# A change to a kernel

A Trainium2 kernel in raw Bass. Each change is traced through the code before it is run; then its result is given, and at the end why.

## The inputs

From the reference program:

~~~python
kernel_name = 'mk_prb_d2_jaxref_r4_bc7f5e'
~~~

The reference program's inputs, by name, type and shape:

~~~text
L0_attn_x: float32 [16, 512, 256]
L0_attn_Wq: float32 [256, 1024]
L0_attn_Wk: float32 [256, 256]
L0_attn_Wv: float32 [256, 256]
L0_attn_Wo: float32 [1024, 256]
L0_attn_polarity_direction: float32 [16]
L0_attn_gtp_gamma: float32 [16]
L0_ffn_g1: float32 [256]
L0_ffn_w_qkv: float32 [256, 768]
L0_ffn_w_o: float32 [256, 256]
L0_ffn_g2: float32 [256]
L0_ffn_w_router: float32 [256, 8]
L0_ffn_w1: float32 [8, 256, 512]
L0_ffn_w2: float32 [8, 512, 256]
L1_attn_w_qkv: float32 [768, 256]
L1_attn_w_out: float32 [256, 256]
L1_attn_b_out: float32 [256]
L1_ffn_W_r: float32 [256, 256]
L1_ffn_W_k: float32 [256, 256]
L1_ffn_W_v: float32 [256, 256]
L1_ffn_mu_r: float32 [256]
L1_ffn_mu_k: float32 [256]
~~~

## The kernel

This version passes the check below. Parts that the changes do not touch are left out, as marked.

~~~python
from contextlib import ExitStack
import concourse.bass as bass
from concourse import mybir
F32 = mybir.dt.float32
BF16 = mybir.dt.bfloat16
F16 = mybir.dt.float16
I32 = mybir.dt.int32
U32 = mybir.dt.uint32
ALU = mybir.AluOpType
ACT = mybir.ActivationFunctionType
AX = mybir.AxisListType
P = 128
B, T, D = 16, 512, 256
NT = T // P
# ... lines 15 to 27 left out
def wait(eng, sem, n):
    if n > 0:
        eng.wait_ge(sem, n)
def experts(nc, a, x1_d, xf_d, gt_d, list_d, K, L):
    ctx = ExitStack()
    with ctx:
# ... lines 34 to 57 left out
        before = sb("before", [P, P], F32)
# ... lines 59 to 108 left out
        with nc.Block() as block:
# ... lines 110 to 274 left out
            def _(pe):
                def choose(e, first, last):
# ... lines 277 to 281 left out
                    for k in range(first, last):
# ... lines 283 to 285 left out
                    if last == COLS:
# ... lines 287 to 329 left out
            def _(act):
                def copy_table(e):
# ... lines 332 to 334 left out
                    nc.scalar.copy(table[0:HIGH, e % 2, :], bank[e % 2][0:HIGH, 0:2 * LOW]).then_inc(table_copied, 1)
                for e in range(AHEAD):
                    copy_table(e)
                for e in range(E):
                    act.wait_ge(xeT_ready, e + 1)
                    for c in range(NC):
                        nc.scalar.copy(xeT[:, c, :], bank[2 + c][:, 0:CAP]).then_inc(xeT_copied, 1)
# ... lines 342 to 354 left out
class Ring:
# ... lines 356 to 364 left out
    def full(self, key, last):
        self.total += 1
        self.order[key] = self.total
        last.then_inc(self.ready, 1)
# ... lines 369 to 377 left out
def layer0(nc, a, x1_d, xf_d, gt_d, bias_d, K):
    ctx = ExitStack()
    with ctx:
# ... lines 381 to 390 left out
        PAIRS, BEATS = 8, 32
# ... lines 392 to 398 left out
        G4, PT = bank[0:4], bank[4:6]
        w0 = sb("w0", [P, NC, 1536], F32)
        w_qkv = sb("w_qkv", [P, NC, 3 * D], F32)
        w_o = sb("w_o", [P, 2, D], F32)
        cos, sin, cos0, sin0 = (sb(n, [P, T], F32) for n in ("cos", "sin", "cos0", "sin0"))
        g1c = sb("g1c", [P, NC], F32)
        g2b = sb("g2b", [P, D], F32)
        w_r = sb("w_r", [P, NC, E], F32)
        mask_b = sb("mask_b", [P, P], BF16)
        mask = sb("mask", [P, T], F32)
        bias = sb("bias", [P, 2, 2, T], F32)
        prob_wo = sb("prob_wo", [P, 2 * (P + 2 * P + 3 * P + 4 * P)], F32)
        prob = [prob_wo[:, P * qt * (qt + 1):P * (qt + 1) * (qt + 2)].rearrange("p (i k) -> p i k", i=2) for qt in range(NT)]
        wo0 = prob_wo[:, 0:8 * D].rearrange("p (g n) -> p g n", g=8)
        qs, ks = sb("qs", [P, HS, T], BF16), sb("ks", [P, HS, T], BF16)
        qT, kT = sb("qT", [P, PAIRS, T], F32), sb("kT", [P, HKV, T], F32)
        v0 = sb("v0", [P, NT, HKV, DH], F32)
        vpad = sb("vpad", [P, NT, HS, 32], F32)
# ... lines 417 to 423 stand in the diff
        xnT = sb("xnT", [P, NC, T], F32)
        projT = sb("projT", [P, NC, T], F32)
        arena = sb("arena", [P, 4, T], F32)
        work = [arena, bias[:, :, :, :].rearrange("p a b q -> p (a b) q")]
        parts_all = sb("parts", [P, 12 * T], BF16)
        parts = [parts_all[:, 3 * T * k:3 * T * (k + 1)].rearrange("p (n q) -> p n q", n=3) for k in range(4)]
        xr = parts_all[:, 0:2 * NT * D].bitcast(F32).rearrange("p (t d) -> p t d", t=NT)
        dump = projT[:, :, :].rearrange("p c (t d) -> p (c t) d", d=D)
        dump2 = xnT[:, :, :].rearrange("p c (t d) -> p (c t) d", d=D)
        max_parts = sb("max_parts", [P, 2, P], BF16)
        max_rest = sb("max_rest", [P, 2, H], F32)
        neg_max = sb("neg_max", [P, 2 * UNITS], F32)
        recip = sb("recip", [P, T // 32], F32)
        blocks = sb("blocks", [P, T], F32)
        dense = sb("dense", [P, T], F32)
        neg_max_g, sums_g, recip_g = (sb(n, [P, UNITS], F32) for n in ("neg_max_g", "sums_g", "recip_g"))
        stats = sb("stats", [P, NT, 6], F32)
        moments = sb("moments", [P, NT, 2], F32)
# ... lines 442 to 451 left out
        ramp, ramp_pos, decay_at = (pts_all[:, T * k:T * (k + 1)] for k in range(3))
        FAR = 1e9
        def bias_of(h):
            return qT[:, h, :] if h < PAIRS else outT[:, h - PAIRS, :]
# ... lines 456 to 461 left out
        s.g_scores, s.g_max, s.g_exp, s.g_recip, s.g_scaled, s.g_scaled_v, s.g_turned, s.g_copied_v, s.g_copied_a, s.g_pv, s.g_out = (
# ... lines 463 to 469 left out
        s.turned_g = sem("rotated_g")
        s.placed = [sem(f"placed{m}") for m in range(5)]
        s.first = [[sem(f"first_{side}_{part}") for part in "hm"] for side in "qk"]
        s.rot_ready, s.high_done, s.rest_ready, s.mid_done, s.low_done, s.stacked = (
            sem(n) for n in ("rot_ready", "high_done", "rest_ready", "mid_done", "low_done", "stacked"))
        s.xp_ready, s.ssq2, s.mean_sq2, s.pow2, s.xf_ready, s.xf_stored = (sem(n) for n in ("xp_ready", "ssq2", "mean_sq2", "pow2", "xf_ready", "xf_stored"))
        s.exp8, s.link, s.router, s.gt_stored, s.x1_stored = (sem(n) for n in ("exp8", "link", "router", "gt_stored", "x1_stored"))
        lo, hi = K.sem_range(numbers)
        def at(u):
            return u // UNITS, u % UNITS // (NT * H), u // H % NT, u % H
        def scaled_on_pool(p, i):
            return i == 0 or p % NT > 1
        def scaled(b, p, i):
            qt = p % NT
            if scaled_on_pool(p, i):
                return s.g_scaled, 6 * (PAIRS * b + p // NT) + (1, 2, 3, 5)[qt] + i
            return s.g_scaled_v, 2 * (PAIRS * b + p // NT) + qt + 1
        def there(c):
# ... lines 488 to 493 stand in the diff
                sp.wait_ge(s.setup, 1)
                sp.dma_start(w_o[:, :, :], a["w_o"]).then_inc(s.loaded, 16)
                sp.dma_start(w_qkv[:, :, :], a["w_qkv"].rearrange("(c p) n -> p c n", p=P)).then_inc(s.loaded, 16)
                sp.dma_start(w0[:, :, 256:1280], a["Wq"].rearrange("(c p) n -> p c n", p=P)).then_inc(s.loaded, 16)
                sp.dma_start(w0[:, :, 0:256], a["Wk"].rearrange("(c p) n -> p c n", p=P)).then_inc(s.loaded, 16)
                sp.dma_start(w0[:, :, 1280:1536], a["Wv"].rearrange("(c p) n -> p c n", p=P)).then_inc(s.loaded, 16)
                sp.dma_start(cos[:, :], a["cos_c"]).then_inc(s.loaded, 16)
                sp.dma_start(sin[:, :], a["sin_c"]).then_inc(s.loaded, 16)
                sp.dma_start(cos0[:, :], a["cos_0"]).then_inc(s.loaded, 16)
                sp.dma_start(sin0[:, :], a["sin_0"]).then_inc(s.loaded, 16)
                sp.dma_start(w_r[:, :, :], a["w_router"].rearrange("(c p) n -> p c n", p=P)).then_inc(s.loaded, 16)
                sp.dma_start(g1c[:, :], a["g1"].rearrange("(c p) -> p c", p=P), allow_slow_non_contiguous=True).then_inc(s.loaded, 16)
                sp.dma_start(g2b[:, :], a["g2"].partition_broadcast(P)).then_inc(s.loaded, 16)
                sp.dma_start(gamma[:, :], a["gamma"].partition_broadcast(P)).then_inc(s.pol_loaded, 16)
                sp.dma_start(pol[:, :], a["pol"].partition_broadcast(P)).then_inc(s.pol_loaded, 16)
                sp.wait_ge(s.loaded, 16 * 12)
            @block.gpsimd
            def _(pool):
# ... lines 512 to 543 left out
        with nc.Block() as block:
            @block.tensor
            def _(pe):
# ... lines 547 to 571 left out
                def values_of(q):
# ... lines 573 to 576 left out
                    if q % QUADS == 0:
                        wait(pe, s.g_out, PAIRS * b)
# ... lines 579 to 606 left out
                        pe.wait_ge(s.exp_ready, UNITS * (b + 1))
                    pe.wait_ge(*scaled(b, p, i))
                    wait(pe, (s.g_copied_v, s.g_copied_a)[i], BEATS * b + p)
                    for j in range(qt + 1):
                        m = nc.tensor.transpose(PT[i][:, j * P:(j + 1) * P], prob[qt][:, i, j * P:(j + 1) * P], ident[:, :])
                    m.then_inc(s.g_turned, 1)
                def values_g(b, g, k):
                    done = BEATS * b + 4 * g + 2 * k + 2
                    pe.wait_ge(s.g_copied_v, done)
                    pe.wait_ge(s.g_copied_a, done)
                    if k == 0:
                        wait(pe, s.g_out, PAIRS * b + g)
                        if g == 0:
                            pe.wait_ge(s.out_turned, 4 * (b + 1))
                            for half in range(2):
                                pe.wait_ge(*W.emptied(("v0", b, half)))
                    last = 2 * k + 1
                    for j in range(last + 1):
# ... lines 625 to 631 stand in the diff
                    if d == 0:
                        if m == 0 and e == 0:
                            for half in range(NC):
                                pe.wait_ge(*W.emptied(("xnT", b, half)))
                        if k == 1:
                            wait(pe, s.g_max, UNITS * b)
                        _, free, n = W.take(key, k)
                        wait(pe, free, n)
                    ins = nc.tensor.matmul(W.bank(key)[:, :], w0[:, d, (2 * m + e) * P:(2 * m + e + 1) * P], xnT[:, d, :], start=d == 0, stop=d == NC - 1)
                    if d == NC - 1:
                        W.full(key, ins)
                def fill_v0(b, t, k):
                    key = ("v0", b, t // 2)
                    if t % 2 == 0:
                        _, free, n = W.take(key, k)
                        wait(pe, free, n)
                    for d in range(NC):
                        ins = nc.tensor.matmul(W.bank(key)[:, (t % 2) * D:(t % 2 + 1) * D], xnT[:, d, t * P:(t + 1) * P], w0[:, d, 1280:1536],
# ... lines 650 to 652 left out
                def fill_wo(b, t, part, k):
                    key = ("wo", b, t // 2)
                    if t % 2 == 0 and part == 0:
                        pe.wait_ge(s.wo_loaded, 16 * (b + 1))
                        pe.wait_ge(s.g_out, PAIRS * (b + 1))
# ... lines 658 to 733 left out
                for n in range(FIRST, LAST):
                    f, r = n // FRAME, n % FRAME
                    c = f + 1
                    if there(f):
                        if r < 64:
                            scores(UNITS * f + r)
                        if r % 4 == 3 and 7 <= r < 64:
                            turn(QUADS * f + (r - 7) // 4)
                        if 11 <= r < 64:
                            turned_scores(UNITS * f + r - 11)
                        for u in TAIL.get(r, ()):
                            turned_scores(UNITS * f + u)
                        if r % 4 == 0 and 16 <= r <= 64:
                            values_of(QUADS * f + (r - 16) // 4)
                        if r == 64:
                            turn(QUADS * f + 15)
                        if r in (67, 69, 71):
                            values_of(QUADS * f + 13 + (r - 67) // 2)
                        if r in (64, 66):
                            scores_g(f, (r - 64) // 2)
                        if r >= 68 and r % 4 == 0:
                            scores_g(f, (r - 64) // 2)
# ... lines 756 to 768 stand in the diff
                        if r in (47, 49, 51, 53, 54, 55, 57, 58):
                            j = (47, 49, 51, 53, 54, 55, 57, 58).index(r)
                            fill_wo(f - 1, 2 + j // 4, j % 4, 0)
                        if r == 52:
                            fill_gT(f - 1, 1)
                    if there(f):
                        if r in (1, 2):
                            fill_proj0(f, 0, 0, r - 1, 0)
                        if r in (3, 5):
                            fill_proj0(f, 0, 1, (r - 3) // 2, 1)
                        if r in (6, 7):
                            fill_proj0(f, 1, 0, r - 6, 0)
                        if r in (9, 10):
                            fill_proj0(f, 1, 1, r - 9, 1)
                        if r in (11, 13):
                            fill_proj0(f, 2, 0, (r - 11) // 2, 0)
                        if r in (14, 15):
                            fill_proj0(f, 2, 1, r - 14, 1)
# ... lines 787 to 824 left out
            def _(dve):
# ... lines 826 to 830 left out
                def make_bias(first, last):
                    for h in range(first, last):
# ... lines 833 to 835 left out
                    for h in range(first, last):
                        d = bias_of(h)
                        dve.wait_ge(s.bias_made, first + last)
# ... lines 839 to 846 left out
                    g, qt = divmod(p, NT)
                    v, w = UNITS * b + 2 * p + i, (qt + 1) * P
                    k = v % UNITS
                    dve.wait_ge(s.g_scores, v + 1)
                    if qt == 0 and i == 0:
                        dve.wait_ge(s.bias_loaded[g % 2], 16 * (4 * b + g // 2 + 1))
                        if g == 0 and b > 0:
                            dve.wait_ge(s.w_ready, W.count(("wo", b - 1, 1)))
                    wait(dve, s.g_turned, v - 7)
                    nc.vector.tensor_tensor_reduce(prob[qt][:, i, :], G4[v % 4][:, 0:w], bias[:, g % 2, i, T - w:T], -1.0 / ROOT, 3.0e38,
                                                   ALU.add, ALU.min, neg_max_g[:, k:k + 1]).then_inc(s.g_max, 1)
                def reciprocal_g(b, p):
                    k = 2 * p
                    dve.wait_ge(s.g_exp, UNITS * b + 2 * p + 2)
                    nc.vector.reciprocal(recip_g[:, k:k + 2], sums_g[:, k:k + 2]).then_inc(s.g_recip, 1)
                    if not scaled_on_pool(p, 1):
                        dve.wait_ge(s.g_recip, BEATS * b + p + 1)
                        v = prob[p % NT][:, 1, :]
                        nc.vector.tensor_scalar(v, v, recip_g[:, k + 1:k + 2], None, ALU.mult).then_inc(s.g_scaled_v, 1)
# ... lines 866 to 876 stand in the diff
                    w = work[(1, 0, 1, 1, 0)[m]]
                    if e == 0:
                        if m == 0 and b > 0:
                            dve.wait_ge(s.g_max, UNITS * b)
                        if m == 1:
                            dve.wait_ge(s.low_done, 4 * (b + 1))
                            wait(dve, s.placed[4], 64 * b)
                        if m == 2:
                            dve.wait_ge(s.placed[0], 128 * (b + 1))
                        if m == 3:
                            dve.wait_ge(s.placed[2], 64 * (b + 1))
                        if m == 4:
                            if there(b + 1):
                                dve.wait_ge(s.low_done, 4 * (b + 2))
                            else:
                                dve.wait_ge(s.placed[1], 64 * (b + 1))
                    dve.wait_ge(s.w_ready, W.count(key))
                    nc.vector.tensor_tensor(w[:, e, :], W.bank(key)[:, :], cos0[:, :], ALU.mult)
                    nc.vector.tensor_tensor(w[:, 3 - e, :], W.bank(key)[:, :], sin0[:, :], ALU.mult).then_inc(W.emptied(key)[0], 1)
                def products(c, k):
                    key = ("qk", c, k)
                    a2, e = divmod(k, 2)
                    if k == 0 and c > 0:
                        dve.wait_ge(s.placed[1], 64 * c)
                    if k == 2:
                        dve.wait_ge(s.low_done, 4 * c + 2)
                    dve.wait_ge(s.w_ready, W.count(key))
                    nc.vector.tensor_tensor(arena[:, e, :], W.bank(key)[:, :], cos[:, :], ALU.mult)
                    nc.vector.tensor_tensor(arena[:, 3 - e, :], W.bank(key)[:, :], sin[:, :], ALU.mult).then_inc(W.emptied(key)[0], 1)
                def turn_out(b, g):
                    dve.wait_ge(s.pv_ready, QUADS * b + NT * (g + 1))
                    wait(dve, s.scaled, 4 * b + g)
                    nc.vector.transpose(blocks[:, :], OT[:, :]).then_inc(s.out_turned, 1)
                    dve.wait_ge(s.out_turned, 4 * b + g + 1)
                    nc.vector.reciprocal(recip[:, :], blocks[:, DS::32]).then_inc(s.inverted, 1)
# ... lines 912 to 926 left out
                def statistics(c, t):
                    if t == 0:
                        dve.wait_ge(s.x_loaded, 16 * (c + 1))
                    nc.vector.bn_stats(stats[:, t, :], x[:, t, :]).then_inc(s.ln, 1)
# ... lines 931 to 937 left out
                def centre(c, t):
                    if t == 0:
                        dve.wait_ge(s.pow_ln, c + 1)
                        if c > 1:
                            dve.wait_ge(s.xf_stored, 16 * (c - 1))
                            for half in range(NC):
                                dve.wait_ge(s.w_ready, W.count(("xfT", c - 2, half)))
                    nc.vector.tensor_scalar(xn[c % 2][:, t, :], x[:, t, :], moments[:, t, 0:1], rstd[:, t:t + 1], ALU.subtract, ALU.mult).then_inc(s.ln, 1)
# ... lines 946 to 995 left out
                for n in range(FIRST, LAST):
# ... lines 997 to 1007 left out
                    if there(f - 1):
                        if r == 1:
                            reciprocal_g(f - 1, 31)
                        if r in (1, 3, 5):
                            copy_g(f - 1, 29 + (r - 1) // 2)
                        if r == 28:
                            add_wo(f - 1, 0)
                        if r == 59:
                            add_wo(f - 1, 1)
                        if r in (24, 26, 32, 37, 41, 48):
                            router(f - 1, 1 + (24, 26, 32, 37, 41, 48).index(r))
                        if r == 53:
                            copy_gT(f - 1)
                    if there(f):
                        if r in (3, 6):
                            rope(f, 0, (r - 3) // 3)
                        if r in (8, 11):
                            rope(f, 1, (r - 8) // 3)
                        if r in (14, 16):
                            rope(f, 2, (r - 14) // 2)
                        if r in (42, 45):
# ... lines 1029 to 1036 stand in the diff
                            turn_back(f, (r - 52) // 26)
                        if r in (94, 102):
                            add_out(f, (r - 94) // 8)
                        if r == 104:
                            dve.wait_ge(s.ssq2, NT * (f + 1))
                            nc.vector.tensor_scalar(mean_sq2[:, :], ssq2[:, :], 1.0 / D, RMS_EPS, ALU.mult, ALU.add).then_inc(s.mean_sq2, 1)
                        if 107 <= r < 111:
                            scale_rms2(f, r - 107)
                        if r == 119:
                            router(f, 0)
                    if there(c):
                        if r == 17:
                            dve.wait_ge(s.ssq, NT * (c + 1))
                            nc.vector.tensor_scalar(mean_sq[:, :], ssq[:, :], 1.0 / D, RMS_EPS, ALU.mult, ALU.add).then_inc(s.mean_sq, 1)
                        if 20 <= r < 24:
# ... lines 1052 to 1059 stand in the diff
                        variance(0)
# ... lines 1061 to 1072 stand in the diff
                        if r == 40:
                            make_bias(6, 12)
                        if r == 67:
                            make_bias(12, 16)
            @block.scalar
            def _(act):
                def decays(first, last):
                    for h in range(first, last):
                        nc.scalar.activation(bias_of(h), decay_at, ACT.Exp, scale=gamma[:, h:h + 1]).then_inc(s.decayed, 1)
                def keep(first, last):
                    for g in range(first, last):
                        tile = qT[:, 2 * g:2 * g + 2, :] if g < PAIRS // 2 else outT[:, 2 * g - PAIRS:2 * g - PAIRS + 2, :]
                        act.wait_ge(s.bias_made, 12 * (g // 3 + 1) if g < 6 else 2 * HQ)
                        nc.scalar.dma_start(bias_d[g], tile.rearrange("p i k -> p (i k)")).then_inc(s.bias_kept, 16)
                def place(q):
                    b, g, qt, _ = at(q * H)
                    act.wait_ge(s.max_turned, q + 1)
                    nc.scalar.copy(qs[96:128, g * H:(g + 1) * H, qt * P:(qt + 1) * P],
                                   MAXT[96:128, 0:P // 2].bitcast(BF16).unsqueeze(1).to_broadcast([32, H, P])).then_inc(s.max_placed, 1)
                def exponentials(u):
                    b, g, qt, i = at(u)
                    q, w = u // H, qt + 1
                    act.wait_ge(s.t_ready, u + 1)
                    wait(act, s.pv_ready, q - 1)
                    if u == 0:
                        act.wait_ge(s.bias_made, 2 * HQ)
                    if u % UNITS == 0:
                        wait(act, s.g_pv, 2 * PAIRS * b)
                    nc.scalar.activation(pts[:, q % 2, i, 0:w, :], TB[u % 2][:, 0:w * P].rearrange("p (j q) -> p j q", j=w),
                                         ACT.Exp, scale=DS ** -0.5).then_inc(s.exp_ready, 1)
                def exponentials_g(b, p, i):
                    qt = p % NT
                    v, k = UNITS * b + 2 * p + i, 2 * p + i
                    act.wait_ge(s.g_max, v + 1)
                    wait(act, s.g_recip, BEATS * (b - 1) + p + 1)
                    nc.scalar.activation(prob[qt][:, i, :], prob[qt][:, i, :], ACT.Exp, bias=neg_max_g[:, k:k + 1], scale=-1.0,
                                         accum_out=sums_g[:, k:k + 1]).then_inc(s.g_exp, 1)
# ... lines 1110 to 1120 stand in the diff
                    if b > 0:
                        act.wait_ge(s.w_ready, W.count(("wo", b - 1, 1)))
                    else:
                        act.wait_ge(s.bias_kept, 16 * PAIRS)
                    nc.scalar.copy(outT[:, g, :], OT[:, :]).then_inc(s.g_out, 1)
                def squares(c, t):
                    act.wait_ge(s.ln, LN_STEPS * c + 2 * NT + 2 + t)
                    if t == 0 and c > 0:
                        act.wait_ge(s.mean_sq, c)
                        act.wait_ge(s.w_ready, W.count(("v", c - 1, 1)))
                    nc.scalar.activation(dump[:, t, :], xn[c % 2][:, t, :], ACT.Square, accum_out=ssq[:, t:t + 1]).then_inc(s.ssq, 1)
                def squares2(b, half):
                    act.wait_ge(*W.emptied(("out", b, half)))
                    if half == 0:
                        act.wait_ge(s.w_ready, W.count(("rope", b, 4, 1)))
                        wait(act, s.mean_sq2, b)
                    for t in (2 * half, 2 * half + 1):
                        nc.scalar.activation(dump2[:, t, :], xn[b % 2][:, t, :], ACT.Square, accum_out=ssq2[:, t:t + 1]).then_inc(s.ssq2, 1)
                def copy_xrT(c, half):
# ... lines 1140 to 1143 left out
                def copy_xnT(c, half):
# ... lines 1145 to 1148 left out
                    nc.scalar.copy(xnT[:, half, :], W.bank(key)[:, :]).then_inc(W.emptied(key)[0], 1)
                def copy_xfT(b, half):
# ... lines 1151 to 1153 left out
                    nc.scalar.copy(xnT[:, half, :], W.bank(key)[:, :]).then_inc(W.emptied(key)[0], 1)
                def high(c, k):
                    act.wait_ge(s.rot_ready, 4 * c + k + 1)
                    if k == 0:
                        for half in range(NC):
                            act.wait_ge(s.w_ready, W.count(("xrT", c, half)))
                        wait(act, s.stacked, 16 * STACKS * c)
                    nc.scalar.copy(parts[k][:, 0, :], arena[:, k % 2, :]).then_inc(s.high_done, 1)
                def mid(c, k):
                    act.wait_ge(s.rest_ready, 4 * c + k + 1)
                    nc.scalar.copy(parts[k][:, 1, :], arena[:, 2 + k % 2, :]).then_inc(s.mid_done, 1)
                def copy_v0(b, half):
                    key = ("v0", b, half)
                    act.wait_ge(s.w_ready, W.count(key))
                    wait(act, s.g_pv, 2 * PAIRS * b)
                    nc.scalar.copy(v0[:, 2 * half:2 * half + 2, :, :], W.bank(key)[:, :].rearrange("p (t k d) -> p t k d", t=2, k=HKV)).then_inc(W.emptied(key)[0], 1)
                def copy_v(c, half):
# ... lines 1171 to 1173 left out
                    nc.scalar.copy(vpad[:, 2 * half:2 * half + 2, :, 0:DS],
# ... lines 1175 to 1180 left out
                for n in range(FIRST, LAST):
# ... lines 1182 to 1193 left out
                            exponentials_g(f, (r - 65) // 2, (r - 65) % 2)
                        if r >= 72 and r % 2 == 0:
                            copy_g(f, (r - 72) // 2)
                        if r >= 80 and r % 8 == 0:
                            copy_out_g(f, (r - 80) // 8)
                    if there(f - 1):
                        if r == 0:
                            exponentials_g(f - 1, 31, 1)
                        if r in (0, 2, 4, 6):
                            copy_g(f - 1, 28 + r // 2)
                        if r in (0, 8):
                            copy_out_g(f - 1, 6 + r // 8)
                    if there(c):
                        if 2 <= r < 6:
                            squares(c, r - 2)
                        if r in (26, 30):
                            copy_xrT(c, (r - 26) // 4)
                        if r in (43, 44):
# ... lines 1212 to 1219 stand in the diff
                            copy_v(c, (r - 106) // 4)
                        if r in (122, 124):
                            copy_xnT(c, (r - 122) // 2)
                    if there(f):
                        if r in (70, 74):
                            copy_v0(f, (r - 70) // 4)
                        if r in (95, 103):
                            squares2(f, (r - 95) // 8)
                        if r in (113, 115):
                            copy_xfT(f, (r - 113) // 2)
                    if c == 0:
                        if r == 1:
                            decays(0, HQ // 2)
                        if r == 31:
                            decays(HQ // 2, HQ)
                        if r == 33:
                            keep(0, 3)
                        if r == 52:
# ... lines 1238 to 1244 left out
            def _(pool):
# ... lines 1246 to 1269 left out
                def rotate(c, a2, half):
                    for e in range(2):
                        pool.wait_ge(*W.emptied(("qk", c, 2 * a2 + e)))
                    nc.gpsimd.tensor_tensor(arena[:, half, :], arena[:, half, :], arena[:, 2 + half, :], (ALU.subtract, ALU.add)[half]).then_inc(s.rot_ready, 1)
# ... lines 1274 to 1279 left out
                def scale_out(b, g):
                    v = blocks[:, :].rearrange("p (n d) -> p n d", d=32)[:, :, 0:DS]
                    to = dense[:, :].rearrange("p (n d) -> p n d", d=32)[:, :, DS * (g % 2):DS * (g % 2 + 1)]
                    pool.wait_ge(s.inverted, 4 * b + g + 1)
                    if g % 2 == 0:
                        wait(pool, s.normal, 2 * b + g // 2)
                    nc.gpsimd.tensor_tensor(to, v, recip[:, :].unsqueeze(2).to_broadcast([P, T // 32, DS]), ALU.mult).then_inc(s.scaled, 1)
                def residual(b, half):
                    rows = slice(2 * half, 2 * half + 2)
                    pool.wait_ge(*W.emptied(("out", b, half)))
                    if half == 0:
                        pool.wait_ge(s.x_again, 16 * (b + 1))
                        wait(pool, s.x1_stored, 16 * b)
                    nc.gpsimd.tensor_tensor(xp[:, rows, :], x[:, rows, :], xn[b % 2][:, rows, :], ALU.add).then_inc(s.xp_ready, 1)
                def power(c):
                    pool.wait_ge(s.ln, LN_STEPS * c + 2 * NT + 1)
                    nc.gpsimd.tensor_tensor(rstd[:, :], var[:, :], minus_half[:, :], ALU.pow).then_inc(s.pow_ln, 1)
                for n in range(FIRST, LAST):
                    f, r = n // FRAME, n % FRAME
# ... lines 1299 to 1305 stand in the diff
                            split(QUADS * f + r // 4)
                        if r >= 68:
                            if scaled_on_pool((r - 68) // 2, r % 2):
# ... lines 1309 to 1316 stand in the diff
                            rotate_g(f, 3, r - 45)
                        if r in (87, 89):
                            rotate_g(f, 4, (r - 87) // 2)
                        if r == 105:
                            pool.wait_ge(s.mean_sq2, f + 1)
                            nc.gpsimd.tensor_tensor(rms2[:, :], mean_sq2[:, :], minus_half[:, :], ALU.pow).then_inc(s.pow2, 1)
                        if r in (103, 106):
                            residual(f, (r - 103) // 3)
                    if there(f - 1) and r < 4:
                        scale(f - 1, (r + 60) // 2, r % 2)
                    if there(c):
                        if r == 18:
                            pool.wait_ge(s.mean_sq, c + 1)
                            nc.gpsimd.tensor_tensor(rms[:, :], mean_sq[:, :], minus_half[:, :], ALU.pow).then_inc(s.pow_rms, 1)
                        if r in (40, 41):
                            rotate(c, 0, r - 40)
                        if r in (49, 50):
# ... lines 1334 to 1341 stand in the diff
                            low(c, 1, (r - 78) // 2)
            @block.sync
            def _(sp):
                def stack(c, side, part):
                    done = (s.high_done, s.mid_done, s.low_done)[part]
                    to, order = ((qs, QUERY), (ks, KEY))[side]
                    for e in range(2):
                        sp.wait_ge(done, 4 * c + 2 * side + e + 1)
                        row = DS * order.index("hml"[part]) + DS // 2 * e
                        sp.dma_start(to[row:row + DS // 2, :, :], parts[2 * side + e][:, part, :]).then_inc(s.stacked if part == 2 else s.first[side][part], 16)
                def again(c, side, part, slot, slots):
                    to, order = ((qs, QUERY), (ks, KEY))[side]
                    at = order.index("hml"[part])
                    assert order[at:at + slots] == order[slot:slot + slots]
                    for k in range(slots):
                        sp.wait_ge(s.first[side][part + k], 32 * (c + 1))
                    sp.dma_start(to[DS * slot:DS * (slot + slots), :, :], to[DS * at:DS * (at + slots), :, :]).then_inc(s.stacked, 16)
                def place_key(b):
                    w = work[1]
# ... lines 1361 to 1378 left out
                for f in range(-1, B + 1):
# ... lines 1380 to 1383 left out
                    if there(f):
                        place_key(f)
                        if f == 0:
                            sp.wait_ge(s.bias_kept, 16 * PAIRS)
# ... lines 1388 to 1447 left out
def layer1(nc, a, x1_d, out_d, K, L):
    ctx = ExitStack()
    with ctx:
# ... lines 1451 to 1508 left out
        def there(c):
            return 0 <= c < B
        def out_at(b, half):
            return (2 * b + half) % OUT_RING
        with nc.Block() as block:
# ... lines 1514 to 1666 left out
            def _(dve):
# ... lines 1668 to 1671 left out
                def products(c, k):
                    a2, e = divmod(k, 2)
                    w = turned[a2]
                    if k == 0:
                        wait(dve, s.low_done, 4 * c)
                    key = ("qk", c, k)
                    dve.wait_ge(s.w_ready, W.count(key))
                    nc.vector.tensor_tensor(w[e][:, :], W.bank(key)[:, :], cos[:, :], ALU.mult)
                    nc.vector.tensor_tensor(w[3 - e][:, :], W.bank(key)[:, :], sin[:, :], ALU.mult).then_inc(W.emptied(key)[0], 1)
# ... lines 1681 to 1684 left out
                def turn_out(b, g):
                    dve.wait_ge(s.pv_ready, QUADS * b + NT * (g + 1))
                    wait(dve, s.scaled, 4 * b + g)
                    nc.vector.transpose(blocks[:, :], OT[:, :]).then_inc(s.out_turned, 1)
                    dve.wait_ge(s.out_turned, 4 * b + g + 1)
                    nc.vector.reciprocal(recip[:, :], blocks[:, DS::32]).then_inc(s.inverted, 1)
# ... lines 1691 to 1707 left out
                def statistics(c, t):
                    if t == 0:
                        dve.wait_ge(s.x_loaded[c % 2], 16 * (c // 2 + 1))
                    nc.vector.bn_stats(stats[:, t, :], x[c % 2][:, t, :]).then_inc(s.ln, 1)
# ... lines 1712 to 1718 left out
                def centre(c, t):
                    dve.wait_ge(s.pow_done, c + 1)
                    if t == 0 and c > 0:
                        dve.wait_ge(s.w_ready, W.count(("xT", c - 1, 1)))
                    nc.vector.tensor_scalar(xn[:, t, :], x[c % 2][:, t, :], moments[:, t, 0:1], rstd[:, t:t + 1],
                                            ALU.subtract, ALU.mult).then_inc(s.ln, 1)
# ... lines 1725 to 1729 left out
                for n in range(FIRST, LAST):
# ... lines 1731 to 1734 left out
                    if there(f - 1):
                        if r == 14:
                            turn_out(f - 1, 3)
# ... lines 1738 to 1741 left out
                    if there(f):
                        if r in (30, 46, 62):
                            turn_out(f, (r - 30) // 16)
                        if r == 51:
                            turn_back(f, 0)
                    if there(c):
                        if r == 4:
                            products(c, 0)
                        if r == 7:
                            products(c, 1)
                        if r == 11:
                            products(c, 2)
                        if r == 14:
                            products(c, 3)
# ... lines 1756 to 1761 left out
                    if there(c + 1):
                        if r in (29, 30, 32, 33):
                            statistics(c + 1, (29, 30, 32, 33).index(r))
                        if r == 37:
                            variance(c + 1)
                        if r in (40, 41, 43, 44):
                            centre(c + 1, (40, 41, 43, 44).index(r))
# ... lines 1769 to 1771 left out
            def _(act):
                def place(q):
                    b, g, qt, _ = at(q * H)
                    act.wait_ge(s.max_turned, q + 1)
                    nc.scalar.copy(qs[b % 2][96:128, g * H:(g + 1) * H, qt * P:(qt + 1) * P],
# ... lines 1777 to 1783 left out
                def high(c, k):
                    act.wait_ge(s.rot_ready, 4 * c + k + 1)
                    if k == 0 and c > 0:
                        act.wait_ge(s.stacked[(c - 1) % 2], 16 * STACKS * ((c - 1) // 2 + 1))
                    nc.scalar.copy(parts[k][:, 0, :], turned[k // 2][k % 2][:, :]).then_inc(s.high_done, 1)
                def mid(c, k):
                    act.wait_ge(s.rest_ready, 4 * c + k + 1)
                    nc.scalar.copy(parts[k][:, 1, :], turned[k // 2][2 + k % 2][:, :]).then_inc(s.mid_done, 1)
                def copy_v(c, half):
# ... lines 1793 to 1795 left out
                    nc.scalar.copy(vpad[c % 2][:, 2 * half:2 * half + 2, :, 0:DS],
# ... lines 1797 to 1814 left out
                def copy_xT(c):
# ... lines 1816 to 1818 left out
                    nc.scalar.copy(xnT[:, 0, 1:T + 1], W.bank(key)[:, :]).then_inc(W.emptied(key)[0], 1)
                for n in range(FIRST, LAST):
# ... lines 1821 to 1828 left out
                    if there(c):
                        if r in (4, 6, 8, 10):
                            previous(c, 1 - (r - 4) // 4, (r - 4) // 2 % 2)
                        if r in (11, 12):
                            high(c, r - 11)
# ... lines 1834 to 1837 left out
                        if r in (21, 22):
                            high(c, r - 19)
# ... lines 1840 to 1850 left out
            def _(pool):
# ... lines 1852 to 1866 left out
                def rotate(c, a2):
                    w = turned[a2]
                    for e in range(2):
                        pool.wait_ge(*W.emptied(("qk", c, 2 * a2 + e)))
                    nc.gpsimd.tensor_tensor(w[0][:, :], w[0][:, :], w[2][:, :], ALU.subtract).then_inc(s.rot_ready, 1)
                    nc.gpsimd.tensor_tensor(w[1][:, :], w[1][:, :], w[3][:, :], ALU.add).then_inc(s.rot_ready, 1)
# ... lines 1873 to 1882 left out
                def scale_out(b, g):
                    v = blocks[:, :].rearrange("p (n d) -> p n d", d=32)[:, :, 0:DS]
                    to = dense[:, :].rearrange("p (n d) -> p n d", d=32)[:, :, DS * (g % 2):DS * (g % 2 + 1)]
                    pool.wait_ge(s.inverted, 4 * b + g + 1)
                    if g % 2 == 0:
                        wait(pool, s.normal, 2 * b + g // 2)
                    nc.gpsimd.tensor_tensor(to, v, recip[:, :].unsqueeze(2).to_broadcast([P, T // 32, DS]), ALU.mult).then_inc(s.scaled, 1)
# ... lines 1890 to 1906 left out
                for n in range(FIRST, LAST):
# ... lines 1908 to 1912 left out
                    if there(f - 1):
                        if r == 0:
                            scale_out(f - 1, 2)
                        if r == 16:
                            scale_out(f - 1, 3)
                    if there(f) and r in (32, 48):
                        scale_out(f, (r - 32) // 16)
                    if there(c):
                        if r == 8:
                            rotate(c, 0)
                        if r == 13:
                            rest(c, 0)
                        if r == 17:
                            rotate(c, 1)
# ... lines 1927 to 1944 left out
            def _(sp):
# ... lines 1946 to 1948 left out
                def stack(c, part, side):
                    done = (s.high_done, s.mid_done, s.low_done)[part]
                    to, order = ((qs, QUERY), (ks, KEY))[side]
                    for e in range(2):
                        sp.wait_ge(done, 4 * c + 2 * side + e + 1)
                        row = DS * order.index("hml"[part]) + DS // 2 * e
                        sp.dma_start(to[c % 2][row:row + DS // 2, :, :], parts[2 * side + e][:, part, :]).then_inc(s.stacked[c % 2] if part == 2 else s.first[side][part], 16)
                def again(c, side, part, slot, slots):
                    to, order = ((qs, QUERY), (ks, KEY))[side]
                    at = order.index("hml"[part])
# ... lines 1959 to 2095 left out
~~~

## The check

Each version is built for the chip and then run in the instruction-level simulator with its race detector on. The run must end, and the outputs must be finite and agree with the reference within bounds. A version can fail by a data race, a semaphore race, a deadlock, NaN or inf, wrong values, a read of memory that it has not written, or a refusal by the build. The simulator fills memory that was never written with NaN and refuses most reads of bytes that still belong to an earlier tile.

## Change 1, to the kernel above

~~~diff
--- before.py
+++ after.py
@@ -417,7 +417,8 @@
         outT = sb("outT", [P, 10, T], F32)
         pts_all = sb("pts", [P, 2 * H * NT * P], F32)
         pts = pts_all[:, :].rearrange("p (b i j q) -> p b i j q", b=2, i=H, j=NT)
-        pts_g = pts_all[:, :].rearrange("p (b i j q) -> p b i j q", b=2, i=2, j=NT)
+        late = pts_all[:, 0:2 * NT * 2 * P].rearrange("p (i j q) -> p i j q", i=2, j=NT)
+        early = pts_all[:, 2 * NT * 2 * P:].rearrange("p (b i j q) -> p b i j q", b=2, i=2, j=2)
         x = sb("x", [P, NT, D], F32)
         xn = [sb(f"xn{k}", [P, NT, D], F32) for k in range(2)]
         xp = sb("xp", [P, NT, D], F32)
@@ -488,6 +489,10 @@
             return 0 <= c < B
         def out_tile(half):
             return 8 + half
+        def pts_g(g, k, i):
+            return late[:, i] if k else early[:, g % 2, i]
+        def pts_free(b, g, k):
+            return 2 * (PAIRS * b + g) - (0 if k else 3)
         with nc.Block() as block:
             @block.sync
             def _(sp):
@@ -625,7 +630,7 @@
                         skip = P if j == last else 0
                         for i in range(2):
                             m = nc.tensor.matmul(OT[64 * i:64 * (i + 1), 2 * P * k + skip:2 * P * (k + 1)], v0[:, j, g // 2, :],
-                                                 pts_g[:, k, i, j, skip:2 * P], start=j == 0, stop=j == last)
+                                                 pts_g(g, k, i)[:, j, skip:2 * P], start=j == 0, stop=j == last)
                     m.then_inc(s.g_pv, 1)
                 def fill_proj0(b, m, e, d, k):
                     key = ("rope", b, m, e)
@@ -756,13 +761,15 @@
                             scores_g(f, (r - 64) // 2 + 1)
                         if r >= 70:
                             turn_g(f, (r - 70) // 2, r % 2)
-                        if r >= 75 and r % 8 in (3, 7):
-                            values_g(f, (r - 75) // 8, (r - 75) // 4 % 2)
+                        if r >= 79 and r % 8 == 7:
+                            for k in range(2):
+                                values_g(f, (r - 79) // 8, k)
                     if there(f - 1):
                         if r < 6:
                             turn_g(f - 1, (r + 58) // 2, r % 2)
-                        if r in (3, 7):
-                            values_g(f - 1, 7, (r - 3) // 4)
+                        if r == 7:
+                            for k in range(2):
+                                values_g(f - 1, 7, k)
                         if r in (17, 18, 19, 21, 22, 23, 26, 27):
                             j = (17, 18, 19, 21, 22, 23, 26, 27).index(r)
                             fill_wo(f - 1, j // 4, j % 4, 0)
@@ -866,11 +873,11 @@
                 def copy_g(b, p):
                     g, qt = divmod(p, NT)
                     dve.wait_ge(s.g_turned, UNITS * b + 2 * p + 1)
-                    wait(dve, s.g_pv, 2 * PAIRS * b + 2 * g + qt // 2 - 1)
+                    wait(dve, s.g_pv, pts_free(b, g, qt // 2))
                     if g == 0:
                         dve.wait_ge(s.pv_ready, QUADS * (b + 1))
                     off = qt % 2 * P
-                    nc.vector.tensor_copy(pts_g[:, qt // 2, 0, 0:qt + 1, off:off + P],
+                    nc.vector.tensor_copy(pts_g(g, qt // 2, 0)[:, 0:qt + 1, off:off + P],
                                           PT[0][:, 0:(qt + 1) * P].rearrange("p (j q) -> p j q", q=P)).then_inc(s.g_copied_v, 1)
                 def rope(b, m, e):
                     key = ("rope", b, m, e)
@@ -1029,8 +1036,8 @@
                             rope(f, 3, (r - 42) // 3)
                         if r in (82, 86):
                             rope(f, 4, (r - 82) // 4)
-                        if r in (30, 46, 62):
-                            turn_out(f, (r - 30) // 16)
+                        if r in (30, 46, 63):
+                            turn_out(f, (30, 46, 63).index(r))
                         if r == 73:
                             turn_out(f, 3)
                         if r in (52, 78):
@@ -1052,8 +1059,8 @@
                             scale_rms(c, r - 20)
                         if r in (34, 39):
                             products(c, (r - 34) // 5)
-                        if r in (62, 66):
-                            products(c, 2 + (r - 62) // 4)
+                        if r in (65, 67):
+                            products(c, 2 + (r - 65) // 2)
                     if c == 0 and r == 0:
                         for t in range(NT):
                             statistics(0, t)
@@ -1061,12 +1068,12 @@
                         for t in range(NT):
                             centre(0, t)
                     if there(c + 1):
-                        if 114 <= r < 118:
-                            statistics(c + 1, r - 114)
-                        if r == 120:
+                        if r in (114, 116, 118, 120):
+                            statistics(c + 1, (r - 114) // 2)
+                        if r == 121:
                             variance(c + 1)
-                        if 123 <= r < 127:
-                            centre(c + 1, r - 123)
+                        if 124 <= r < 128:
+                            centre(c + 1, r - 124)
                     if c == 0:
                         if r == 25:
                             make_bias(0, 6)
@@ -1110,11 +1117,11 @@
                 def copy_g(b, p):
                     g, qt = divmod(p, NT)
                     act.wait_ge(s.g_turned, UNITS * b + 2 * p + 2)
-                    wait(act, s.g_pv, 2 * PAIRS * b + 2 * g + qt // 2 - 1)
+                    wait(act, s.g_pv, pts_free(b, g, qt // 2))
                     if g == 0:
                         act.wait_ge(s.pv_ready, QUADS * (b + 1))
                     off = qt % 2 * P
-                    nc.scalar.copy(pts_g[:, qt // 2, 1, 0:qt + 1, off:off + P],
+                    nc.scalar.copy(pts_g(g, qt // 2, 1)[:, 0:qt + 1, off:off + P],
                                    PT[1][:, 0:(qt + 1) * P].rearrange("p (j q) -> p j q", q=P)).then_inc(s.g_copied_a, 1)
                 def copy_out_g(b, g):
                     act.wait_ge(s.g_pv, 2 * PAIRS * b + 2 * g + 2)
@@ -1212,8 +1219,8 @@
                             high(c, r - 43)
                         if r in (51, 52):
                             mid(c, r - 51)
-                        if r in (70, 71):
-                            high(c, r - 68)
+                        if r in (71, 72):
+                            high(c, r - 69)
                         if r in (75, 77):
                             mid(c, 2 + (r - 75) // 2)
                         if r in (106, 110):
@@ -1299,7 +1306,7 @@
                     c = f + 1
                     if c == 0 and r == 0:
                         power(0)
-                    if there(c + 1) and r == 121:
+                    if there(c + 1) and r == 122:
                         power(c + 1)
                     if there(f):
                         if r < 64 and r % 4 == 3:
@@ -1309,8 +1316,8 @@
                                 scale(f, (r - 68) // 2, r % 2)
                         if r in (6, 8, 12, 13, 17, 18):
                             rotate_g(f, (6, 8, 12, 13, 17, 18).index(r) // 2, (6, 8, 12, 13, 17, 18).index(r) % 2)
-                        if r in (32, 48, 64):
-                            scale_out(f, (r - 32) // 16)
+                        if r in (32, 48, 66):
+                            scale_out(f, (32, 48, 66).index(r))
                         if r == 75:
                             scale_out(f, 3)
                         if r in (45, 46):
@@ -1334,8 +1341,8 @@
                             rest(c, 0, r - 49)
                         if r in (54, 56):
                             low(c, 0, (r - 54) // 2)
-                        if r in (66, 67):
-                            rotate(c, 1, r - 66)
+                        if r in (69, 70):
+                            rotate(c, 1, r - 69)
                         if r in (73, 74):
                             rest(c, 1, r - 73)
                         if r in (78, 80):
~~~

### Trace

1. Hunks, in order.
- `pts_g` is split into `late` (columns 0:2048 of `pts_all`) and `early` (2048 onward, indexed by `g % 2`).
- Helpers `pts_g(g, k, i)` and `pts_free(b, g, k)` are added.
- The `values_g` operand becomes `pts_g(g, k, i)[:, j, skip:2 * P]`. Its calls move to r = 79, 87, ..., 127 and next-frame r = 7, both k together.
- DVE and ACT `copy_g` get a new wait on `s.g_pv` and new destinations.
- DVE `turn_out` 2 moves 62 to 63.
- `products` 2, 3 move from 62, 66 to 65, 67.
- Statistics go to 114, 116, 118, 120, variance to 121, centre to 124..127.
- ACT `high` 2, 3 go to 71, 72.
- Pool `power` goes to 122, `scale_out` 2 to 66, `rotate` 1 to 69, 70.

2. Shapes. `at(u)` and the calls give H = 4, UNITS = 64, QUADS = 16, NT = 4. `pts_all` has 2*4*4*128 = 4096 columns. `late` takes 2*4*2*128 = 2048 columns, so q = 256. `early` takes 2048 = 2*2*2*256, so q = 256. `late[:, i]` and `early[:, g % 2, i]` both leave [P, j, 256]. For k = 0, qt is 0 or 1, so `0:qt + 1` stops at j = 1, inside j=2. For k = 1, j reaches 3, inside 4. Total space is unchanged, and the views do not overlap.

3. Are all bytes read also written? For k = 0, qt 0 writes j 0, columns 0:128. qt 1 writes j 0 and 1, columns 128:256. The matmul reads j 0 in full and j 1 from `skip` = 128. For k = 1, qt 2 writes j 0..2 low and qt 3 writes j 0..3 high. The reads are j 0..2 in full and j 3 high. Each read byte has its writer, DVE for i = 0 and ACT for i = 1. `done = BEATS * b + 4 * g + 2 * k + 2` is waited on both copy semaphores.

4. Is reuse guarded? `values_g(b, g, k)` brings `g_pv` to 2(8b+g)+k+1.
- `late` at g was last read by (g-1, 1), which gives 2(8b+g). `pts_free` gives exactly that.
- `early` at g was last read by (g-2, 0), count 2(8b+g-2)+1 = 2(8b+g)-3. This also matches.
- First trip b = 0, g = 0: the values are 0 and -3, and `wait` skips both.
- Middle b = 1, g = 3: `late` waits 22, which is (2, 1); `early` waits 19, which is (1, 0).
- Last g = 7, b = 15: 254 and 251, both reachable.

5. Does the shared array clash with the small-score phase? `copy_g` at g = 0 waits `s.pv_ready, QUADS * (b + 1)`. Later g follow on the same engine queue behind that wait, and the semaphore only grows. In the other direction, `exponentials` at `u % UNITS == 0` waits `s.g_pv, 2 * PAIRS * b`, the total of all sixteen earlier `values_g`. The weaker early wait therefore does not expose the next frame.

6. Can the later `values_g` stall the copies? PE runs `turn_g` for p at r = 70+2p and 71+2p. At r = 79 it has turned p = 4, after p = 3 was copied. It then issues (0,0) and (0,1), which need 4 copies. p = 4 and 5 wait for -1 relative to 16b, already true. p = 6 waits for 16b+2, satisfied by r = 79, and turn p = 7 at r = 84 comes later. For g = 6, r = 127. For g = 7, turn p = 31 is at next r = 4, 5 and the values are at 7. ACT `copy_out_g(7)` is at r = 8. No cycle closes here.

7. OT accumulation. k = 0 finishes both of its j before k = 1 starts. The two i halves are partitions 0:64 and 64:128, different quadrants. The Trainium skill's PSUM page says a first matmul clears bits, not data, over bank and quadrants. The k = 1 start clears bits of a group already complete, and its data stays. The k == 0 wait on `g_out` protects the preceding copy out. At g = 0 `out_turned` (DVE r = 73) and the `v0` copies (ACT 70, 74) precede PE r = 79.

8. `turn_out` 2 at DVE 63 needs `pv_ready` 16b+12, which PE `values_of` reaches at r = 60, and `scaled` 4b+2 from Pool r = 48. It signals `inverted`, used by Pool `scale_out` 2 at 66. `turn_out` 3 at 73 needs `scaled` 4b+3, which follows. `recip` and `blocks` are thus not rewritten early.

9. Rotation chain. `products(c, 2)` at 65 waits `low_done` 4c+2, Pool r = 54, 56. `rotate(c, 1, 0)` at 69 waits both emptied counts, DVE 65 and 67. ACT `high` 71, 72 follows the rotates; Pool `rest` 73, 74, ACT `mid` 75, 77 and `low` 78, 80 follow. `rope` m = 4 at 82 waits `low_done, 4 * (b + 2)` before it overwrites `arena`. At 68 Pool also runs `scale`, which depends on DVE, ACT and PE work in the large-score phase; none of that printed work waits for `rotate`.

10. Does moving `products` close a cycle with PE? The queue in r = 64..67 also contains the large-score maxima, which wait `g_scores` from PE `scores_g` at 64 and 66. If PE had to take the bank of qk 2 again at r ≤ 63, it would stall on DVE 65, while DVE would stall on PE 64. If the second ring bank is one of G4, `scores_g` could also wait on `products`. The qk fill positions and bank choices are left out, as are the bank waits of `scores_g`. Two facts are printed. `fill_wo` uses k = 0 until r = 58, emptied by `add_wo` at 59. The rope fills in this part of the frame alternate k 0 and 1. Neither settles the qk pair. This remains a possible deadlock, not a shown one.

11. Layer norm. Statistics at 114..120 precede variance at 121, `power` at 122 and `centre` from 124; the `s.ln` order and number are the same. `centre` ends at 127, and `squares` of that tile is at next r = 2 with its own `s.ln` wait. `router` at 119 falls between statistics calls without incrementing `s.ln` in any printed line. Initial tile 0 keeps its separate path.

12. Weighing. The riskiest new access is the `early` write with the weaker wait. It is closed by `return 2 * (PAIRS * b + g) - (0 if k else 3)`, exact for two slots. No race, unwritten read or illegal operand follows from the printed lines. The remaining risk is a deadlock around the moved `products` against unseen fills. The forecast is a pass, with deadlock as the chief alternative.

Verdict before the run: it passes the check (chance of passing: 73 in 100).

### Result

The version passed the check.

## Why change 1 passed

A near version deadlocked:

~~~text
DeadlockException: Deadlock detected!
simulate(): machine quiescent with 22 timeline(s) still parked — deadlock:
  Core 0: PE waits for DVE, DVE waits for PE.
  Core 0: PE is stuck at I-817 (Matmult, kernel.py:588): l0_out_turned (Sem115) is 2 and must be >= 3. DVE I-22430 (StreamTranspose, kernel.py:916) would add 1, but comes 4 instructions after I-22426, where DVE is stuck; 61 more instructions would add to it.
  Core 0: DVE is stuck at I-22426 (EventSemaphore, just before kernel.py:863): l0_g_scores (Sem116) is 0 and must be >= 1. PE I-827 (Matmult, kernel.py:606) would add 1, but comes 7 instructions after I-817, where PE is stuck; 1023 more instructions would add to it.
[cut]
~~~

From that version to this one:

~~~diff
--- before.py
+++ after.py
@@ -1037,6 +1037,6 @@
                         if r in (82, 86):
                             rope(f, 4, (r - 82) // 4)
-                        if r in (30, 46, 64):
-                            turn_out(f, (30, 46, 64).index(r))
+                        if r in (30, 46, 63):
+                            turn_out(f, (30, 46, 63).index(r))
                         if r == 73:
                             turn_out(f, 3)
~~~

The tightest place is `turn_out(f, 2)`, moved from r = 62 to 63. At r = 64 PE runs `values_of(12)` before the first `scores_g`. The message shows PE at a Matmult needing `l0_out_turned` >= 3. That this is `values_of(12)`, the first product of group 3 overwriting OT, is likely, since its own wait is among the left-out lines. `turn_out(0, 2)` supplies the third increment.

With 64 in place of 63, DVE was stuck on `l0_g_scores` >= 1, the wait `dve.wait_ge(s.g_scores, v + 1)` for v = 0, and its transpose came 4 instructions later. PE's first `g_scores` increment came 7 instructions after its own stuck Matmult. Each queue held the other's release behind its blocked head.

`if r in (30, 46, 63):` puts the transpose in the preceding DVE beat, ahead of that wait. Its own needs, `pv_ready` 16b+12 from PE r = 60 and `scaled` 4b+2 from Pool r = 48, come from earlier beats. The deciding rule, that each engine issues its own program in order, is read from the code and the message.

The new slots hold too: `pts_free` returns 2(8b+g) for `late` and 2(8b+g)-3 for `early`, the exact counts at which each slot's last reader finished.

On a chip. No chip run of this version is shown, and a pass in the simulator leaves that open.

The trace in hindsight. The forecast was right. Step 4 settled slot reuse, and its numbers recount correctly. Step 8 checked what `turn_out` 2 needs and its Pool consumer, but not PE's need for its `out_turned` before `scores_g`, the real risk of this move. Step 10 saw the PE and DVE coupling at r = 64, but only for `products`; it rested on left-out qk fills, and the passing run settles that doubt.

False in step 5: "the total of all sixteen earlier `values_g`"; the total is 16b, sixteen only for b = 1. False in step 10: "The rope fills in this part of the frame alternate k 0 and 1"; the printed alternating fills stand at r = 1 to 15, not 64 to 67.

To carry over. When a call moves by a beat in one in-order queue, list who waits for its increment and check that the call still stands before any wait of its own queue that this waiting engine serves only later.
